# A change to a kernel

A Trainium2 kernel in Tile for eight cores. Each change is traced through the code before it is run; then its result is given, and at the end why.

## The inputs

From the reference program:

~~~python
kernel_name = 'mk_adaln_ffn_d1_seqx_r4_00b0e8'
~~~

The reference program's inputs, by name, type and shape, before any split over the cores:

~~~text
x: bfloat16 [32, 64, 1024]
cond_128: bfloat16 [32, 128]
fside_S_0: bfloat16 [64]
L0_cond_weight: bfloat16 [64, 16, 9]
L0_cond_c_weight: bfloat16 [64, 128]
L0_ffn_W: bfloat16 [1024, 1024]
L0_ffn_b: bfloat16 [1024]
L0_ffn_A: bfloat16 [4, 8, 1024]
L0_ffn_Bm: bfloat16 [4, 1024, 8]
L0_ffn_Wr: bfloat16 [4, 1024]
~~~

## The kernel

This version passes the check below.

~~~python
import numpy as np
import ml_dtypes
import concourse.bass as bass
from concourse import mybir
from concourse.libnrt import (
    PhysicalAddress,
    get_dma_mask_from_physical,
    logical_to_physical_core_id,
)
BF = mybir.dt.bfloat16
F32 = mybir.dt.float32
ACTF = mybir.ActivationFunctionType
ALU = mybir.AluOpType
AX = mybir.AxisListType
POOL = mybir.EngineType.Pool
SP = mybir.EngineType.SP
L = 1024
LB = 1032
GROUPS = [list(range(8))]
NARM = 256
CW = 256
def input_shard_spec():
    pair = ("core_a", "core_b")
    every = ("core_a", "core_b", "hbm")
    return {
        "x": (pair, None, None),
        "cond_128": (every, None),
        "L0_ffn_W": ("hbm", None),
        "L0_ffn_b": ("hbm",),
        "L0_ffn_Bm": (None, "hbm", None),
    }
def route(arm, rank):
    dst = logical_to_physical_core_id(
        arm.logical - arm.logical % 8 + rank, arm.node_id_4, trn_type="TRN2")
    pa = PhysicalAddress.from_phys(dst)
    return dict(pid=pa.pnc, routing_id=pa.rid,
                dma_engine_mask=get_dma_mask_from_physical(arm.pa.phys, dst))
def kernel(tc, ins, outs):
    with tc.manual_schedule():
        build(tc, ins, outs)
def build(tc, ins, outs):
    nc = tc.nc
    x, cond, side = ins["x"], ins["cond_128"], ins["fside_S_0"]
    cw, ccw = ins["L0_cond_weight"], ins["L0_cond_c_weight"]
    W, b, A, Bm, Wr = (ins["L0_ffn_" + k] for k in ("W", "b", "A", "Bm", "Wr"))
    out = outs[0]
    consts = np.zeros((128, 160), dtype=np.float32)
    consts[:, :128] = np.eye(128)
    for p in range(128):
        g = p // 16 % 2
        consts[p, 128 + 16 * g:144 + 16 * g] = 1.0
    ctab = nc.inline_tensor(consts.astype(ml_dtypes.bfloat16), name="ctab")
    with tc.tile_pool(name="sb", bufs=1) as sb, \
            tc.tile_pool(name="ps", bufs=1, space=bass.MemoryType.PSUM) as ps:
        cst = sb.tile([128, 160], BF, name="cst")
        wn = sb.tile([64, 144], BF, name="wn")
        xs = [sb.tile([128, 2, LB], BF, name=f"xs{t}") for t in range(2)]
        xr = [sb.tile([128, 2, 512], BF, name=f"xr{s}") for s in range(2)]
        sm = sb.tile([128, 128], BF, name="sm")
        srow = sb.tile([128, 64], BF, name="srow")
        ones = sb.tile([128, 128], BF, name="ones")
        ga_n = sb.tile([36, L], BF, name="ga_n")
        b_n = sb.tile([128, 4, 4, 8], BF, name="b_n")
        b_p = sb.tile([128, 4, 4, 8], BF, name="b_p")
        bt = sb.tile([128, 512], BF, name="bt")
        wnat = [sb.tile([128, L], BF, name=f"wnat{i}") for i in range(4)]
        WT = sb.tile([128, 8, 36 + 512], BF, name="WT")
        wz = sb.tile([128, 256], BF, name="wz")
        wdup = sb.tile([64, 11, 2, 16], BF, name="wdup")
        mk32 = sb.tile([128, 2], F32, name="mk32")
        prp = [sb.tile([128, 128], BF, name=f"prp{i}") for i in range(4)]
        yT = [sb.tile([128, 8, 2, 2, 32], BF, name=f"yT{t}") for t in range(2)]
        yS = [sb.tile([128, 8, 128], BF, name=f"yS{t}") for t in range(2)]
        recv = [sb.tile([128, 8, CW], BF, name=f"rv{k}") for k in range(8)]
        nc.scalar.dma_start(out=wn[:], in_=cw.rearrange("o c k -> o (c k)"))
        nc.scalar.preload_act_table(ACTF.Exp)
        nc.gpsimd.dma_start(out=cst[:], in_=ctab[:, :])
        for t in range(2):
            flat = xs[t][:].rearrange("p n l -> p (n l)")
            for lo, hi in ((0, 4), (1027, LB + 4), (LB + 1027, 2 * LB)):
                nc.vector.memset(flat[:, lo:hi], 0.0)
        nc.vector.memset(wz[:], 0.0)
        nc.vector.memset(sm[:], 0.0)
        nc.vector.memset(srow[:], 0.0)
        nc.gpsimd.dma_start(out=sm[0:64, :], in_=ccw[:, :])
        nc.gpsimd.dma_start(out=sm[64:68, :], in_=cond[:, :])
        nc.vector.memset(ones[:], 1.0)
        nc.vector.memset(wdup[:, 0], 0.0)
        nc.vector.memset(wdup[:, 10], 0.0)
        nc.vector.memset(bt[:], 0.0)
        for i in range(4):
            nc.vector.memset(prp[i][:, 32:128], 0.0)
            nc.vector.memset(prp[i][:, 32:33], 1.0)
        def load_w(eng, i):
            eng.dma_start(out=wnat[i][:], in_=W[i * 128:(i + 1) * 128, :])
        def load_r(eng, h, s):
            g = h ^ s
            eng.dma_start(
                out=xr[s][:],
                in_=x[4 * g:4 * g + 4, :, h * 512:(h + 1) * 512]
                .rearrange("(t n) c l -> (n c) t l", t=2))
        def load_x(h, t, n, gp):
            src = x[4 * h + 2 * t + n, gp * 32:gp * 32 + 32, :]
            nc.sync.dma_start(
                out=xs[t][gp * 64:gp * 64 + 64, n, 4:1027],
                in_=bass.AP(tensor=src.tensor, offset=src.offset,
                            ap=[[1, 2], [L, 32], [1, L - 1]]))
        for arm in tc.SwitchCoreId([SP], n=NARM):
            h = arm.logical % 2
            for n in range(2):
                for gp in range(2):
                    load_x(h, 0, n, gp)
            nc.sync.dma_start(out=ga_n[32:36, :], in_=Wr[:, :])
            load_w(nc.sync, 0)
            load_w(nc.sync, 1)
            load_w(nc.sync, 2)
            load_w(nc.sync, 3)
        nc.gpsimd.dma_start(out=srow[0:1, :], in_=side.rearrange("(a c) -> a c", a=1))
        nc.gpsimd.dma_start(out=ga_n[0:32, :], in_=A.rearrange("e r i -> (e r) i"))
        nc.gpsimd.dma_start(out=b_n[:], in_=Bm.rearrange("e (p j) r -> p e j r", j=4))
        with tc.collective(
            replica_groups=GROUPS, sems=12,
            shared_outs=[t_[:] for t_ in (*yS, *recv)],
        ) as cc:
            nc.gpsimd.dma_start(out=bt[32:33, :], in_=b.rearrange("(a c) -> a c", a=1))
            ident = cst[:, 0:128]
            misc = ps.tile([128, 512], F32, name="misc")
            def warm(n):
                for i in range(n):
                    nc.tensor.matmul(misc[:, 256:512], wz[:, 0:128], wz[:], start=True, stop=True)
            warm(10)
            wv = wn[:].rearrange("o (c k) -> o k c", k=9)
            nc.vector.tensor_copy(wdup[:, 1:10, 0, :], wv)
            nc.scalar.copy(wdup[:, 1:10, 1, :], wv)
            nc.vector.tensor_copy(mk32[:], cst[:, 128:160:16])
            pw = [ps.tile([128, 5, 32], F32, name=f"pw{i}", tag="bank", bufs=7) for i in range(2)]
            for d in range(10):
                for gp in range(2):
                    nc.tensor.matmul(
                        pw[d % 2][gp * 64:gp * 64 + 64, d // 2, :],
                        wdup[:, d:d + 2].rearrange("o s g c -> o (s g c)"),
                        cst[0:64, gp * 32:gp * 32 + 32], start=True, stop=True)
            t2 = sb.tile([128, 6, 4, 32], BF, name="t2")
            def toeplitz(r):
                m0 = r // 2
                src = pw[1 - r % 2]
                dst = t2[:, m0:m0 + 5, r, :]
                if r % 2 == 0:
                    nc.vector.tensor_tensor(
                        out=dst, in0=src[:],
                        in1=cst[:, 128:160].unsqueeze(1).to_broadcast([128, 5, 32]), op=ALU.mult)
                else:
                    for g in range(2):
                        nc.scalar.activation(
                            dst[:, :, 16 * g:16 * g + 16], src[:, :, 16 * g:16 * g + 16],
                            ACTF.Copy, scale=mk32[:, g:g + 1])
            smT = sb.tile([128, 68], BF, name="smT")
            beta = sb.tile([128, 4, 2, 32], F32, name="beta")
            def context():
                pm = ps.tile([128, 128], BF, name="pm", tag="bank", bufs=7)
                nc.tensor.transpose(pm[:], sm[:], ident)
                nc.vector.tensor_copy(smT[:], pm[:, 0:68])
            def bias():
                pb = ps.tile([128, 4, 64], F32, name="pb", tag="bank", bufs=7)
                nc.tensor.matmul(
                    pb[:], ones[:], srow[:].unsqueeze(1).to_broadcast([128, 4, 64]),
                    start=True, stop=False, skip_group_check=True)
                for n in range(4):
                    nc.tensor.matmul(
                        pb[:, n, :], smT[:, 64 + n:65 + n].to_broadcast([128, 128]), smT[:, 0:64],
                        start=False, stop=True, skip_group_check=True)
                nc.vector.tensor_copy(beta[:].rearrange("p n g c -> p n (g c)"), pb[:])
            prT = [sb.tile([128, 128], BF, name=f"prT{i}") for i in range(4)]
            def conv_half(t, hh):
                pc = [ps.tile([128, 4, 2, 32], F32, name=f"pc{gp}", tag="bank", bufs=7)
                      for gp in range(2)]
                for n in range(2):
                    for m in (1, 2, 3, 4, 0, 5):
                        for gp in range(2):
                            r0, r1 = (0, 2) if m == 0 else (2, 4) if m == 5 else (0, 4)
                            o = 512 * hh + 2 * m
                            nc.tensor.matmul(
                                pc[gp][:, r0:r1, n, :],
                                xs[t][gp * 64:gp * 64 + 64, n, o:o + 509:4],
                                t2[gp * 64:gp * 64 + 64, m, r0:r1, :],
                                start=(m == 1), stop=(m == 5), skip_group_check=True)
                return pc
            def conv_evac(t, hh, pc):
                for gp in range(2):
                    nc.vector.tensor_tensor(
                        out=yT[t][:, 4 * hh:4 * hh + 4, :, gp, :], in0=pc[gp][:],
                        in1=beta[:, 2 * t:2 * t + 2, gp, :].unsqueeze(1)
                        .to_broadcast([128, 4, 2, 32]),
                        op=ALU.add)
            def pos(kt):
                o = 512 * (kt // 4) + kt % 4
                return slice(o, o + 509, 4)
            def wtrans(ot):
                halves = []
                for i in range(2):
                    pt = ps.tile([128, 4, 128], BF, name="ptw", tag="bank", bufs=7)
                    for kt in range(4):
                        nc.tensor.transpose(pt[:, kt, :], wnat[ot][:, pos(4 * i + kt)], ident)
                    halves.append(pt)
                return halves
            def wmove(ot, engine):
                pt = ps.tile([128, 8, 128], BF, name="ptw", tag="bank", bufs=7)
                for kt in range(8):
                    nc.tensor.transpose(pt[:, kt, :], wnat[ot][:, pos(kt)], ident)
                dst = WT[:, :, 36 + 128 * ot:164 + 128 * ot]
                if engine is nc.scalar:
                    nc.scalar.copy(dst, pt[:])
                else:
                    nc.vector.tensor_copy(dst, pt[:])
            def wcopy(ot, i, pt, engine):
                dst = WT[:, 4 * i:4 * i + 4, 36 + 128 * ot:164 + 128 * ot]
                if engine is nc.scalar:
                    nc.scalar.copy(dst, pt[:])
                else:
                    nc.vector.tensor_copy(dst, pt[:])
            def router_weights():
                pg = ps.tile([128, 8, 36], BF, name="pga", tag="bank", bufs=7)
                for kt in range(8):
                    nc.tensor.transpose(pg[:, kt, :], ga_n[:, pos(kt)], cst[0:36, 0:36])
                nc.scalar.copy(WT[:, :, 0:36], pg[:])
            def lora_transpose():
                nc.scalar.copy(b_p[:], b_n[:].rearrange("p e j r -> p j e r"))
                pbt = ps.tile([128, 128], BF, name="pbt", tag="bank", bufs=7)
                nc.tensor.transpose(pbt[:], b_p[:].rearrange("p j e r -> p (j e r)"), ident)
                return pbt
            def lora_copy(pbt):
                btv = bt[0:32, :].rearrange("k (p j) -> k j p", j=4)
                for j in range(4):
                    nc.scalar.activation(btv[:, j], pbt[32 * j:32 * j + 32, :], ACTF.Copy, scale=2.0)
            def ycol(tl, kt):
                t = tl // 2
                return yS[t][:, kt, :] if tl % 2 else yT[t][:, kt].rearrange("p n g c -> p (n g c)")
            def logits(tl):
                pg = misc[:, 36 * tl:36 * tl + 36]
                for kt in range(8):
                    nc.tensor.matmul(
                        pg, ycol(tl, kt), WT[:, kt, 0:36], start=(kt == 0), stop=(kt == 7))
                return pg
            def gates(tl, pg):
                nmx = sb.tile([128, 1], F32, name=f"nmx{tl}")
                nc.vector.tensor_reduce(
                    out=nmx[:], in_=pg[:, 32:36], axis=AX.X, op=ALU.max, negate=True)
                ex = sb.tile([128, 4], F32, name=f"ex{tl}")
                sme = sb.tile([128, 1], F32, name=f"sme{tl}")
                nc.scalar.activation(ex[:], pg[:, 32:36], ACTF.Exp, bias=nmx[:], accum_out=sme[:])
                return ex, sme
            def gates_end(tl, pg, ex, sme):
                rs = sb.tile([128, 1], F32, name=f"rs{tl}")
                nc.vector.reciprocal(rs[:], sme[:])
                nc.vector.scalar_tensor_tensor(
                    out=prp[tl][:, 0:32].rearrange("p (e r) -> p e r", e=4),
                    in0=pg[:, 0:32].rearrange("p (e r) -> p e r", e=4), scalar=rs[:],
                    in1=ex[:].unsqueeze(2).to_broadcast([128, 4, 8]), op0=ALU.mult, op1=ALU.mult)
            def ptrans(tl, copy=nc.vector.tensor_copy):
                ppt = ps.tile([128, 128], BF, name="ppt", tag="bank", bufs=7)
                nc.tensor.transpose(ppt[:], prp[tl][:], ident)
                copy(prT[tl][:], ppt[:])
            acc = {}
            def base(k, between={}, with_logits=False):
                tl, c = k % 4, k // 4
                g = 36 if with_logits else 0
                po = ps.tile([128, g + CW], F32, name="po", tag="bank", bufs=7)
                for kt in range(8):
                    if kt in between:
                        between[kt]()
                    nc.tensor.matmul(
                        po[:], ycol(tl, kt), WT[:, kt, 36 + c * CW - g:36 + (c + 1) * CW],
                        start=(kt == 0), stop=False, skip_group_check=True)
                acc[k] = po[:, g:g + CW]
                return po[:, 0:36]
            def fin(k):
                tl, c = k % 4, k // 4
                po = acc.pop(k)
                sl = slice(c * CW, (c + 1) * CW)
                nc.tensor.matmul(po, prT[tl][:], bt[:, sl], start=False, stop=True,
                                 skip_group_check=True)
                nc.vector.tensor_tensor(
                    out=recv[k][:, 0, :], in0=po, in1=xr[tl % 2][:, tl // 2, sl], op=ALU.add)
            ov = out.rearrange("(p g t n) c l -> (n c) p g t l", g=2, t=2, n=2)
            def store(k, p0, p1):
                tl, c = k % 4, k // 4
                for h in range(2):
                    o = h * 512 + c * CW
                    nc.sync.dma_start(
                        out=ov[:, p0:p1, h ^ (tl % 2), tl // 2, o:o + CW],
                        in_=recv[k][:, 2 * p0 + h:2 * p1:2, :])
            late = {0: 10, 7: 11}
            def gather(arm, k):
                rank = arm.logical % 8
                if rank:
                    cc.remote_dma(
                        recv[k][:, rank, :], recv[k][:, 0, :],
                        remote_sem=cc.sems[late[k] if k in late and rank >= 4 else 2 + k],
                        **route(arm, 0))
                elif k in late:
                    cc.wait_inc(cc.sems[2 + k], 48, acquire=[recv[k][:, 1:4, :]])
                    store(k, 0, 2)
                    cc.wait_inc(cc.sems[late[k]], 32, acquire=[recv[k][:, 4:8, :]])
                    store(k, 2, 4)
                else:
                    cc.wait_inc(cc.sems[2 + k], 80, acquire=[recv[k][:, 1:8, :]])
                    store(k, 0, 4)
            def swap(arm, t):
                cc.remote_dma(
                    yS[t][:], yT[t][:].rearrange("p k n g c -> p k (n g c)"),
                    remote_sem=cc.sems[t], **route(arm, arm.logical % 8 ^ 1))
            def exchange_0(ks):
                for arm in tc.SwitchCoreId([POOL, SP], n=NARM):
                    rank = arm.logical % 8
                    if rank == 0:
                        cc.wait_entry_barrier(synchronizes=[])
                    swap(arm, 0)
                    for k in ks:
                        gather(arm, k)
                cc.wait_inc(cc.sems[0], 16, acquire=[yS[0][:]])
            def exchange_1(ks):
                for arm in tc.SwitchCoreId([POOL, SP], n=NARM):
                    gather(arm, ks[0])
                    swap(arm, 1)
                    for k in ks[1:]:
                        gather(arm, k)
                cc.wait_inc(cc.sems[1], 16, acquire=[yS[1][:]])
            def exchange_2(ks):
                for arm in tc.SwitchCoreId([POOL, SP], n=NARM):
                    for k in ks:
                        gather(arm, k)
            def chain(tl, pg):
                gates_end(tl, pg, *gates(tl, pg))
            warm(1)
            toeplitz(0)
            toeplitz(1)
            toeplitz(3)
            context()
            toeplitz(2)
            warm(2)
            bias()
            conv_evac(0, 0, conv_half(0, 0))
            router_weights()
            conv_evac(0, 1, conv_half(0, 1))
            nc.vector.memset(xr[0][:, :, 0:1], 0.0)
            for arm in tc.SwitchCoreId([SP], n=NARM):
                h = arm.logical % 2
                load_r(nc.sync, h, 0)
                for n in range(2):
                    for gp in range(2):
                        load_x(h, 1, n, gp)
                load_r(nc.sync, h, 1)
            w0 = wtrans(0)
            pbt = lora_transpose()
            wcopy(0, 0, w0[0], nc.scalar)
            wcopy(0, 1, w0[1], nc.vector)
            w1 = wtrans(1)
            wcopy(1, 0, w1[0], nc.scalar)
            pg = logits(0)
            wcopy(1, 1, w1[1], nc.vector)
            g = gates(0, pg)
            wmove(2, nc.scalar)
            lora_copy(pbt)
            gates_end(0, pg, *g)
            wmove(3, nc.vector)
            base(0, {7: lambda: ptrans(0)})
            base(4, {2: lambda: fin(0)})
            fin(4)
            exchange_0([0, 4])
            pg = base(1, with_logits=True)
            gates_end(1, pg, *gates(1, pg))
            conv_evac(1, 0, conv_half(1, 0))
            pc = conv_half(1, 1)
            conv_evac(1, 1, pc)
            ptrans(1, nc.scalar.copy)
            base(5, {4: lambda: fin(1)})
            pg = logits(2)
            g = gates(2, pg)
            fin(5)
            gates_end(2, pg, *g)
            exchange_1([1, 5])
            base(2)
            base(6, {0: lambda: ptrans(2), 3: lambda: fin(2)})
            pg = logits(3)
            g = gates(3, pg)
            fin(6)
            gates_end(3, pg, *g)
            base(3)
            base(7, {0: lambda: ptrans(3), 3: lambda: fin(3)})
            fin(7)
            exchange_2([2, 6, 3, 7])
~~~

## The check

Each version is built for the chip and then run in the instruction-level simulator with its race detector on. The run must end, and the outputs must be finite and agree with the reference within bounds. A version can fail by a data race, a semaphore race, a deadlock, NaN or inf, wrong values, a read of memory that it has not written, or a refusal by the build. The simulator fills memory that was never written with NaN and refuses most reads of bytes that still belong to an earlier tile. Tile gives a tile its slot at its first write; tiles of one tag take their slots in the order in which the code first writes them, while other ready work may be reordered; a deadlock over slots is found when the kernel is built. The race detector takes semaphore waits and drains, with what follows from them, as order. Queue order serves between TensorE's matmuls and transposes, except in the row-tile case below; on another engine it does not order a compute instruction's write after an earlier compute instruction's read, whatever the distance. It also counts as data races, when nothing orders them, two engines on one PSUM bank and 32-partition quadrant, reads included; two matmuls from different row tiles of one tiling mode into one bank and quadrant; and two Pool instructions in which different Q7 cores both read or both write the same 16 partitions, the cores being counted from each operand's start partition. A wait on an engine's compute instruction covers its earlier compute instructions. Most reads of SBUF or PSUM bytes last written under another tensor's name are refused, padding included.

## Change 1, to the kernel above

~~~diff
--- before.py
+++ after.py
@@ -14,6 +14,7 @@
 AX = mybir.AxisListType
 POOL = mybir.EngineType.Pool
 SP = mybir.EngineType.SP
+ACT = mybir.EngineType.Activation
 L = 1024
 LB = 1032
 GROUPS = [list(range(8))]
@@ -44,15 +45,11 @@
     cw, ccw = ins["L0_cond_weight"], ins["L0_cond_c_weight"]
     W, b, A, Bm, Wr = (ins["L0_ffn_" + k] for k in ("W", "b", "A", "Bm", "Wr"))
     out = outs[0]
-    consts = np.zeros((128, 160), dtype=np.float32)
-    consts[:, :128] = np.eye(128)
-    for p in range(128):
-        g = p // 16 % 2
-        consts[p, 128 + 16 * g:144 + 16 * g] = 1.0
+    consts = np.eye(128, dtype=np.float32)
     ctab = nc.inline_tensor(consts.astype(ml_dtypes.bfloat16), name="ctab")
     with tc.tile_pool(name="sb", bufs=1) as sb, \
             tc.tile_pool(name="ps", bufs=1, space=bass.MemoryType.PSUM) as ps:
-        cst = sb.tile([128, 160], BF, name="cst")
+        cst = sb.tile([128, 128], BF, name="cst")
         wn = sb.tile([64, 144], BF, name="wn")
         xs = [sb.tile([128, 2, LB], BF, name=f"xs{t}") for t in range(2)]
         xr = [sb.tile([128, 2, 512], BF, name=f"xr{s}") for s in range(2)]
@@ -66,8 +63,7 @@
         wnat = [sb.tile([128, L], BF, name=f"wnat{i}") for i in range(4)]
         WT = sb.tile([128, 8, 36 + 512], BF, name="WT")
         wz = sb.tile([128, 256], BF, name="wz")
-        wdup = sb.tile([64, 11, 2, 16], BF, name="wdup")
-        mk32 = sb.tile([128, 2], F32, name="mk32")
+        wd = sb.tile([64, 11, 16], BF, name="wd")
         prp = [sb.tile([128, 128], BF, name=f"prp{i}") for i in range(4)]
         yT = [sb.tile([128, 8, 2, 2, 32], BF, name=f"yT{t}") for t in range(2)]
         yS = [sb.tile([128, 8, 128], BF, name=f"yS{t}") for t in range(2)]
@@ -85,8 +81,7 @@
         nc.gpsimd.dma_start(out=sm[0:64, :], in_=ccw[:, :])
         nc.gpsimd.dma_start(out=sm[64:68, :], in_=cond[:, :])
         nc.vector.memset(ones[:], 1.0)
-        nc.vector.memset(wdup[:, 0], 0.0)
-        nc.vector.memset(wdup[:, 10], 0.0)
+        nc.vector.memset(wd[:, 0:11:10], 0.0)
         nc.vector.memset(bt[:], 0.0)
         for i in range(4):
             nc.vector.memset(prp[i][:, 32:128], 0.0)
@@ -99,17 +94,18 @@
                 out=xr[s][:],
                 in_=x[4 * g:4 * g + 4, :, h * 512:(h + 1) * 512]
                 .rearrange("(t n) c l -> (n c) t l", t=2))
-        def load_x(h, t, n, gp):
-            src = x[4 * h + 2 * t + n, gp * 32:gp * 32 + 32, :]
-            nc.sync.dma_start(
-                out=xs[t][gp * 64:gp * 64 + 64, n, 4:1027],
+        def load_x(eng, h, t, n, q):
+            src = x[4 * h + 2 * t + n, 16 * q:16 * q + 16, :]
+            eng.dma_start(
+                out=xs[t][32 * q:32 * q + 32, n, 4:1027],
                 in_=bass.AP(tensor=src.tensor, offset=src.offset,
-                            ap=[[1, 2], [L, 32], [1, L - 1]]))
-        for arm in tc.SwitchCoreId([SP], n=NARM):
+                            ap=[[1, 2], [L, 16], [1, L - 1]]))
+        for arm in tc.SwitchCoreId([SP, ACT], n=NARM):
             h = arm.logical % 2
             for n in range(2):
-                for gp in range(2):
-                    load_x(h, 0, n, gp)
+                for q in range(2):
+                    load_x(nc.sync, h, 0, n, q)
+                    load_x(nc.scalar, h, 0, n, 2 + q)
             nc.sync.dma_start(out=ga_n[32:36, :], in_=Wr[:, :])
             load_w(nc.sync, 0)
             load_w(nc.sync, 1)
@@ -129,33 +125,24 @@
                 for i in range(n):
                     nc.tensor.matmul(misc[:, 256:512], wz[:, 0:128], wz[:], start=True, stop=True)
             warm(10)
-            wv = wn[:].rearrange("o (c k) -> o k c", k=9)
-            nc.vector.tensor_copy(wdup[:, 1:10, 0, :], wv)
-            nc.scalar.copy(wdup[:, 1:10, 1, :], wv)
-            nc.vector.tensor_copy(mk32[:], cst[:, 128:160:16])
-            pw = [ps.tile([128, 5, 32], F32, name=f"pw{i}", tag="bank", bufs=7) for i in range(2)]
+            nc.vector.tensor_copy(wd[:, 1:10], wn[:].rearrange("o (c k) -> o k c", k=9))
+            pw = [ps.tile([128, 5, 16], F32, name=f"pw{i}", tag="bank", bufs=7) for i in range(2)]
             for d in range(10):
-                for gp in range(2):
-                    nc.tensor.matmul(
-                        pw[d % 2][gp * 64:gp * 64 + 64, d // 2, :],
-                        wdup[:, d:d + 2].rearrange("o s g c -> o (s g c)"),
-                        cst[0:64, gp * 32:gp * 32 + 32], start=True, stop=True)
-            t2 = sb.tile([128, 6, 4, 32], BF, name="t2")
+                for q in range(4):
+                    nc.tensor.matmul(
+                        pw[d % 2][32 * q:32 * q + 32, d // 2, :],
+                        wd[:, d:d + 2].rearrange("o s c -> o (s c)"),
+                        cst[0:64, 16 * q:16 * q + 16], start=True, stop=True)
+            t2 = sb.tile([128, 6, 4, 16], BF, name="t2")
             def toeplitz(r):
                 m0 = r // 2
-                src = pw[1 - r % 2]
                 dst = t2[:, m0:m0 + 5, r, :]
                 if r % 2 == 0:
-                    nc.vector.tensor_tensor(
-                        out=dst, in0=src[:],
-                        in1=cst[:, 128:160].unsqueeze(1).to_broadcast([128, 5, 32]), op=ALU.mult)
+                    nc.vector.tensor_copy(dst, pw[1][:])
                 else:
-                    for g in range(2):
-                        nc.scalar.activation(
-                            dst[:, :, 16 * g:16 * g + 16], src[:, :, 16 * g:16 * g + 16],
-                            ACTF.Copy, scale=mk32[:, g:g + 1])
+                    nc.scalar.copy(dst, pw[0][:])
             smT = sb.tile([128, 68], BF, name="smT")
-            beta = sb.tile([128, 4, 2, 32], F32, name="beta")
+            beta = sb.tile([128, 4, 64], BF, name="beta")
             def context():
                 pm = ps.tile([128, 128], BF, name="pm", tag="bank", bufs=7)
                 nc.tensor.transpose(pm[:], sm[:], ident)
@@ -169,29 +156,34 @@
                     nc.tensor.matmul(
                         pb[:, n, :], smT[:, 64 + n:65 + n].to_broadcast([128, 128]), smT[:, 0:64],
                         start=False, stop=True, skip_group_check=True)
-                nc.vector.tensor_copy(beta[:].rearrange("p n g c -> p n (g c)"), pb[:])
+                nc.vector.tensor_scalar_mul(beta[:], pb[:], 1.0 / 32)
             prT = [sb.tile([128, 128], BF, name=f"prT{i}") for i in range(4)]
             def conv_half(t, hh):
-                pc = [ps.tile([128, 4, 2, 32], F32, name=f"pc{gp}", tag="bank", bufs=7)
-                      for gp in range(2)]
+                pc = [ps.tile([128, 4, 2, 16], F32, name=f"pc{q}", tag="bank", bufs=7)
+                      for q in range(4)]
+                for q in range(4):
+                    row = slice(32 * q, 32 * q + 32)
+                    nc.tensor.matmul(
+                        pc[q][:], ones[row, :],
+                        beta[row, 2 * t:2 * t + 2, 16 * q:16 * q + 16].unsqueeze(1)
+                        .to_broadcast([32, 4, 2, 16]),
+                        start=True, stop=False, skip_group_check=True)
                 for n in range(2):
                     for m in (1, 2, 3, 4, 0, 5):
-                        for gp in range(2):
+                        for q in range(4):
+                            row = slice(32 * q, 32 * q + 32)
                             r0, r1 = (0, 2) if m == 0 else (2, 4) if m == 5 else (0, 4)
                             o = 512 * hh + 2 * m
                             nc.tensor.matmul(
-                                pc[gp][:, r0:r1, n, :],
-                                xs[t][gp * 64:gp * 64 + 64, n, o:o + 509:4],
-                                t2[gp * 64:gp * 64 + 64, m, r0:r1, :],
-                                start=(m == 1), stop=(m == 5), skip_group_check=True)
+                                pc[q][:, r0:r1, n, :], xs[t][row, n, o:o + 509:4],
+                                t2[row, m, r0:r1, :],
+                                start=False, stop=(m == 5), skip_group_check=True)
                 return pc
             def conv_evac(t, hh, pc):
-                for gp in range(2):
-                    nc.vector.tensor_tensor(
-                        out=yT[t][:, 4 * hh:4 * hh + 4, :, gp, :], in0=pc[gp][:],
-                        in1=beta[:, 2 * t:2 * t + 2, gp, :].unsqueeze(1)
-                        .to_broadcast([128, 4, 2, 32]),
-                        op=ALU.add)
+                for q in range(4):
+                    copy = nc.scalar.copy if q % 2 else nc.vector.tensor_copy
+                    g = 16 * (q % 2)
+                    copy(yT[t][:, 4 * hh:4 * hh + 4, :, q // 2, g:g + 16], pc[q][:])
             def pos(kt):
                 o = 512 * (kt // 4) + kt % 4
                 return slice(o, o + 509, 4)
@@ -257,22 +249,23 @@
                     in0=pg[:, 0:32].rearrange("p (e r) -> p e r", e=4), scalar=rs[:],
                     in1=ex[:].unsqueeze(2).to_broadcast([128, 4, 8]), op0=ALU.mult, op1=ALU.mult)
             def ptrans(tl, copy=nc.vector.tensor_copy):
-                ppt = ps.tile([128, 128], BF, name="ppt", tag="bank", bufs=7)
-                nc.tensor.transpose(ppt[:], prp[tl][:], ident)
-                copy(prT[tl][:], ppt[:])
+                ppt = misc[:, 192:256].bitcast(BF)
+                nc.tensor.transpose(ppt, prp[tl][:], ident)
+                copy(prT[tl][:], ppt)
             acc = {}
-            def base(k, between={}, with_logits=False):
+            def base(k, between={}, split=False):
                 tl, c = k % 4, k // 4
-                g = 36 if with_logits else 0
-                po = ps.tile([128, g + CW], F32, name="po", tag="bank", bufs=7)
-                for kt in range(8):
-                    if kt in between:
-                        between[kt]()
-                    nc.tensor.matmul(
-                        po[:], ycol(tl, kt), WT[:, kt, 36 + c * CW - g:36 + (c + 1) * CW],
-                        start=(kt == 0), stop=False, skip_group_check=True)
-                acc[k] = po[:, g:g + CW]
-                return po[:, 0:36]
+                po = ps.tile([128, CW], F32, name="po", tag="bank", bufs=7)
+                w = CW // 2 if split else CW
+                for i in range(8 * CW // w):
+                    if i in between:
+                        between[i]()
+                    j, kt = i // 8 * w, i % 8
+                    nc.tensor.matmul(
+                        po[:, j:j + w], ycol(tl, kt),
+                        WT[:, kt, 36 + c * CW + j:36 + c * CW + j + w],
+                        start=(i == 0), stop=False, skip_group_check=True)
+                acc[k] = po[:]
             def fin(k):
                 tl, c = k % 4, k // 4
                 po = acc.pop(k)
@@ -315,6 +308,8 @@
                     if rank == 0:
                         cc.wait_entry_barrier(synchronizes=[])
                     swap(arm, 0)
+                    for q in range(4):
+                        load_x(nc.gpsimd, rank % 2, 1, 1, q)
                     for k in ks:
                         gather(arm, k)
                 cc.wait_inc(cc.sems[0], 16, acquire=[yS[0][:]])
@@ -331,7 +326,7 @@
                         gather(arm, k)
             def chain(tl, pg):
                 gates_end(tl, pg, *gates(tl, pg))
-            warm(1)
+            warm(2)
             toeplitz(0)
             toeplitz(1)
             toeplitz(3)
@@ -346,9 +341,8 @@
             for arm in tc.SwitchCoreId([SP], n=NARM):
                 h = arm.logical % 2
                 load_r(nc.sync, h, 0)
-                for n in range(2):
-                    for gp in range(2):
-                        load_x(h, 1, n, gp)
+                for q in range(4):
+                    load_x(nc.sync, h, 1, 0, q)
                 load_r(nc.sync, h, 1)
             w0 = wtrans(0)
             pbt = lora_transpose()
@@ -362,18 +356,24 @@
             wmove(2, nc.scalar)
             lora_copy(pbt)
             gates_end(0, pg, *g)
-            wmove(3, nc.vector)
-            base(0, {7: lambda: ptrans(0)})
-            base(4, {2: lambda: fin(0)})
+            base(0)
+            ptrans(0)
+            w3 = wtrans(3)
+            wcopy(3, 0, w3[0], nc.vector)
+            wcopy(3, 1, w3[1], nc.scalar)
+            fin(0)
+            base(4, split=True)
             fin(4)
             exchange_0([0, 4])
-            pg = base(1, with_logits=True)
+            pg = logits(1)
             gates_end(1, pg, *gates(1, pg))
             conv_evac(1, 0, conv_half(1, 0))
+            base(1)
+            ptrans(1, nc.scalar.copy)
             pc = conv_half(1, 1)
+            fin(1)
             conv_evac(1, 1, pc)
-            ptrans(1, nc.scalar.copy)
-            base(5, {4: lambda: fin(1)})
+            base(5)
             pg = logits(2)
             g = gates(2, pg)
             fin(5)
~~~

### Trace

1. The diff, hunk by hunk.
- `ACT` is added as an engine name.
- `consts` and `cst` shrink from 160 to 128 columns, losing the mask columns.
- `wdup` [64,11,2,16] becomes `wd` [64,11,16]; `mk32` goes; one stepped memset covers indices 0 and 10.
- `load_x` takes an engine and a 16-channel group q, writing 32 partitions. The first switch runs on SP and ACT.
- `pw` is [128,5,16], filled at partitions 32q; `t2` is [128,6,4,16]; `toeplitz` becomes a plain copy; `beta` becomes bf16, scaled by 1/32.
- `conv_half` uses four row tiles and four banks, with a bias matmul first; `conv_evac` becomes copies on VectorE and ScalarE.
- `ptrans` moves from a "bank" slot to `misc[:, 192:256]` as bf16.
- `base` loses `with_logits` and gains `split`.
- `exchange_0` loads xs[1], n=1, on Pool; the later SP switch loads only n=0.
- The main sequence is reordered: ptrans, `wtrans(3)`, `fin`, `logits(1)`, `base(1)`, with one more warm matmul.

2. Constants. Remaining uses are `cst[:, 0:128]`, `cst[0:36, 0:36]` and `cst[0:64, 16q:16q+16]`. All lie below 128, and `mk32` has no reader left. Closed.

3. Who writes `wd`? `wd[:, 0:11:10]` names indices 0 and 10, and the VectorE copy fills 1..9. The pw matmul reads d and d+1: 0,1 on the first trip, 4,5 at d=4, and 9,10 on the last. Every element is written first.

4. The pw matmul: the stationary operand is [64, 32] with column s*16+c, the moving operand an identity slice [64,16], and the output partitions 32q..32q+31. For q=3 the output starts at 96, a column position that the Trainium skill allows. All these matmuls share one row position. Four start flags fall in one bank but in different quadrants, and nothing accumulates. Slots d//2 = 0..4 of both tiles are filled. Closed.

5. Does partition order match the load? `[[1, 2], [L, 16], [1, L - 1]]` gives partition 32q + 16s + c, with x shifted by s. The weight partition is 32q + 16s + c too. Destination 4..1026 is disjoint from the memset ranges. The highest column read is 512+10+508 = 1030, below 1032 and inside the zeroed tail. Only even columns are read, so column 1026 supplies x[1022] and x[1023], and the 1023-element run suffices.

6. `t2` coverage: r=0,1 write m 0..4 and r=2,3 write m 1..5. The convolution reads r 0:2 at m=0, r 2:4 at m=5, and all r between. No unwritten element is read. ScalarE reads only pw[0] and VectorE only pw[1], so their banks differ.

7. Bias value. `pb` holds the same bias row on all 128 partitions, since `ones` spreads srow row 0 and the smT column is broadcast. After scaling, 32 rows times ones return the bias. Scaling by 1/32 is exact in the exponent; what remains is one bf16 rounding of beta. Is that too coarse? The sum is rounded to bf16 in yT anyway, so the added error is of that size.

8. Accumulation in `pc[q]`. The bias matmul names all 4*2*16 = 128 columns with start=True, setting their bits over 128 partitions. All later writes use start=False and add. The earlier `start=(m == 1)` has gone, so n=1 does not clear anything. Operand shapes: the moving beta has free dims 4 (step 0), 2, 16; t2 has r and 16. Both operands of each matmul start at partition 32q, a legal row position.

9. Do row tiles collide? Each `pc[q]` is a separate tile, hence a separate bank, and every matmul into it comes from row tile q. The loop interleaves q across four banks only. A bank's next user follows its evacuation by VectorE or ScalarE, on which PE waits, so the row-tile exception to queue order does not apply.

10. Evacuation: group q goes to `yT[.., q // 2, 16*(q%2) : +16]`, channel 16q. Even q goes to VectorE and odd q to ScalarE, on different banks and disjoint yT bytes. Output free dims are 4, 2, 16. Correct.

11. Slots of "bank", 7 plus misc = 8 banks. In order: pw0, pw1, pm, pb, pc0..pc2 take seven; pc3 needs a freed slot, such as that of pw0, whose readers toeplitz(1) and (3) are issued earlier. `pga` takes another slot that is already freed. The second half takes four slots whose tiles are already evacuated in code order. Later `pbt` lives across w1 and wmove(2): 1+2+1 at most. Around `base(1)` and `conv_half(1, 1)` one po and four pc are live, five in all; `fin(1)` waits only for ptrans(1). No cycle.

12. `ptrans` in misc: 64 fp32 columns are 128 bf16, between logits (0..143) and warm (256..511). Input and output are both bf16, unit step, even count. The Trainium skill says such a transpose clears the bank's bits; could it break an open logits group? Every logits call runs its eight matmuls together, with ptrans outside them. po lies elsewhere. No group is broken.

13. Bank collision on misc: ptrans(tl) reads prp[tl], written by gates_end after its last pg read, itself after the Exp through sme. So PE writes after both readers. The copy reads `misc`, and the following logits is a PE write to the same tensor, ordered by the tracked dependency on that bank. ptrans(1) uses ScalarE and logits(2) waits for it likewise. Closed.

14. `base(4, split=True)`: w=128, i=0..15. i=0 is j=0, kt=0, start; i=7 ends the first half; i=8 is j=128, kt=0 without start. The first start cleared the whole 2 KiB bank, so i=8 overwrites and i=9..15 add. The last WT column is 36+256+256 = 548, the end. Unsplit gives eight trips with j=0. `between` keys 0 and 3 still fit.

15. WT order: base(0) reads columns 36..291, from ot 0 and 1. wtrans(3) and its copies precede base(4), and wmove(2) precedes both. `logits(1)` replaces the combined tile; it reads yS[0] after the wait on sems[0].

16. Moved loads. xs[1] n=0 is loaded on SP, n=1 on Pool in every arm of `exchange_0`, before conv_half(1, 0). `rank % 2` equals `arm.logical % 2`. Could Pool block? It follows swap(0), which reads yT[0] only, and precedes the gathers, so no wait for fin stands before it. A plain copy from Pool is legal, and ACT issuing plain copies is legal too; neither casts. Tile supplies their completion waits. No cc semaphore count changes: 48, 32 and 80 still have the same senders.

17. Forecast. No fault was met. The riskiest new access is the bf16 transpose into `misc`, closed by gates_end writing prp[tl] before it and the copy reading misc before the next logits. The residual doubt lies in builder acceptance of the 64x32 and 32x128 tiles, the bitcast and ACT arms. A pass is forecast.

Verdict before the run: it passes the check (chance of passing: 83 in 100).

### Result

The version passed the check.

## Why change 1 passed

A near version read memory that it had not written, or went out of bounds:

~~~text
concourse.bass_interp.WorkerFailure: Worker process crashed during simulation: 1 (exit code 1), 2 (exit code 1), 3 (exit code 1), 4 (exit code 1), 5 (exit code 1), 6 (exit code 1), 7 (exit code 1), 8 (exit code 1)
Worker 1 raised RuntimeError: Attempt to read data for sbuf tensor yS0_128 (id: 32) accessed memory that's uninitialized
(The other workers' errors are in this exception's `raised`, and on stderr.)
~~~

From that version to this one:

~~~diff
--- before.py
+++ after.py
@@ -364,9 +364,8 @@
             fin(0)
             base(4, split=True)
+            fin(4)
+            exchange_0([0, 4])
             pg = logits(1)
-            g = gates(1, pg)
-            fin(4)
-            gates_end(1, pg, *g)
-            exchange_0([0, 4])
+            gates_end(1, pg, *gates(1, pg))
             conv_evac(1, 0, conv_half(1, 0))
             base(1)
~~~

`logits(1)` is the first reader of `yS[0]`, because `ycol` returns `yS[t]` for odd `tl`. Those bytes arrive only from the partner core's `swap(arm, 0)`. What makes the read wait is `cc.wait_inc(cc.sems[0], 16, acquire=[yS[0][:]])`, at the end of `exchange_0`. That call holds no engine: it makes this core's later accesses to the acquired buffer wait for the count.

In the passing version `exchange_0([0, 4])` stands before `pg = logits(1)`, so the logits matmuls carry the wait. The near version called `logits(1)` ahead of `exchange_0([0, 4])`; the read came before the declaration, nothing held it, and the message reports uninitialized `yS0_128` on worker 1; all eight workers crashed, but the errors of the other seven are not printed here. The rule comes from the code and the semantics of `wait_inc`, and the message confirms the effect.

The change took away `base(1, with_logits=True)`, which stood after `exchange_0` and had the same protection. The new `logits(1)` call had to stay behind that call. The other new risk, four row tiles in the convolution, is kept right by one `pc[q]` tile, hence one bank, per row tile.

On a chip. No chip run of this version is shown, and a pass in the simulator leaves that open.

The trace in hindsight. The forecast was right. Step 15 decided it: "it reads yS[0] after the wait on sems[0]" is the line the near version breaks, though step 17 ranked the `misc` transpose as riskiest instead.

Step 11's count, "one po and four pc are live, five in all", is right. Its words "waits only for ptrans(1)" are too narrow, since `fin(1)` also reads `bt`, `xr` and base(1)'s sum; all of these are written earlier in code order, so "No cycle" stands.

The pass settles step 17's doubts on builder acceptance of the tiles, bitcast and ACT arms.

To carry over. When a read of a remotely filled buffer is moved or split out of another call, check that it still follows, in code order, the `wait_inc` whose `acquire=` names that buffer.
